# A change to a kernel

A Trainium2 kernel in raw Bass. Each change is traced through the code before it is run; then its result is given, and at the end why.

## The inputs

From the reference program:

~~~python
kernel_name = 'mk_adaln_ffn_d2_seqx_r8_1f5007'
~~~

The reference program's inputs, by name, type and shape:

~~~text
x: float32 [64, 32, 512]
cond_128: float32 [64, 128]
fside_S_0: float32 [32]
L0_cond_weight: float32 [32, 8, 9]
L0_cond_c_weight: float32 [32, 128]
L0_ffn_weight: float32 [512, 512]
L1_cond_W0: float32 [128, 128]
L1_cond_b0: float32 [128]
L1_cond_W1: float32 [128, 128]
L1_cond_b1: float32 [128]
L1_cond_W2: float32 [128, 8]
L1_cond_b2: float32 [8]
L1_cond_weight: float32 [8, 32, 32, 1]
L1_cond_bias_k: float32 [8, 32]
L1_ffn_kernel: bool [512, 512]
L1_ffn_scale: float32 []
~~~

## The kernel

This version passes the check below. Parts that the changes do not touch are left out, as marked.

~~~python
from contextlib import ExitStack
import concourse.bass as bass
from concourse import mybir
P = 128
F32 = mybir.dt.float32
F32R = mybir.dt.float32r
F16 = mybir.dt.float16
U8 = mybir.dt.uint8
ALU = mybir.AluOpType
ACT = mybir.ActivationFunctionType
AX_X = mybir.AxisListType.X
QMAX = 127.0
HALF_BIAS = 1536.0
ROUND = 1.5 * 2.0 ** 23 + 0x6600
TINY = 1.2e-38
def adaln_ffn(nc, x, cond, fside, conv_w, cond_w, ffn0_w, w0, b0, w1, b1, w2, b2, mix_w, mix_b,
              ffn1_w, ffn1_scale, out):
    B, C, L = x.shape
    D = cond.shape[1]
    _, CG, TAPS = conv_w.shape
    G = C // CG
    NK = w2.shape[1]
    NB = P // C
    NT = B // NB
    LC = L // P
    PAD = TAPS // 2
    SH = 2
    MS = (TAPS + 1) // SH
    CH = C // 2
    GH = G // 2
    NR = P // (CH * SH)
    HL = L // SH
    XW = L + 2 * PAD
    OL = P // C
    OH = C // OL
    NQ = B * C // 512
    NX = 2
    NX1 = 6
    NH = 3
    WARM = (9, 3, 4)
    assert D == P and CH * SH == C and NR == 4 and MS * SH == TAPS + 1 and NT == 16 and NQ == 4
    x_rows = x.rearrange("b c l -> (b c) l")
    out_rows = out.rearrange("b c l -> (b c) l")
    with ExitStack() as ctx:
        def sb(name, shape, dt=F32):
            return ctx.enter_context(nc.sbuf_tensor(name, shape, dt))
        def sem(name):
            return ctx.enter_context(nc.semaphore(name))
        ident = sb("ident", [P, P])
        ident_h = sb("ident_h", [P, P], F16)
        ones = sb("ones", [P, P])
        ones_r = sb("ones_r", [2, P], F32R)
        ones_h = sb("ones_h", [P, 512], F16)
        half_col = sb("half_col", [P, 1])
        table_col = sb("table_col", [P, 2])
# ... lines 56 to 58 left out
        low_high = sb("low_high", [P, 2])
        ident_p = sb("ident_p", [P, P], F16)
        conv_raw = sb("conv_raw", [C, CG, TAPS])
        conv_spread = sb("conv_spread", [C, SH, MS, G, CG, SH])
        conv_st = sb("conv_st", [P, MS, CH, SH])
        fside_row = sb("fside_row", [1, C])
        fside_rep = sb("fside_rep", [1, 2, NB, CH, SH])
        bias_col = sb("bias_col", [P, 2, NT])
        cond_raw = sb("cond_raw", [B, D])
        cond_w_raw = sb("cond_w_raw", [C, D])
        cond_T = sb("cond_T", [D, B])
        cond_wT = sb("cond_wT", [D, 2, NB, CH, SH])
        q_raw = sb("q_raw", [P, LC, L])
        q_round = sb("q_round", [P, LC, L])
        q_max = sb("q_max", [P, 3, LC])
        q_inv = sb("q_inv", [P, LC])
        wq = sb("wq", [P, LC, L], F16)
        w_scale = sb("w_scale", [P, L])
# ... lines 77 to 89 left out
        att_s = sb("att_s", [B, 4])
        att_T = sb("att_T", [NK, B])
        aggb = sb("aggb", [B, 2, C], F32R)
        aggb_row = sb("aggb_row", [2, B * C], F32R)
        aggb_bc = sb("aggb_bc", [P, NT, P])
        mix = sb("mix", [P, NT, P])
        agg_sb = sb("agg_sb", [P, OH * B])
        xs = sb("xs", [P, NX, 2, NB, XW])
        ysb = sb("ysb", [P, 4, 2, HL])
        row_max = sb("row_max", [P, 2, 2, 2])
        row_swap = sb("row_swap", [P, 2, 2, 2])
        row_both = sb("row_both", [P, 2, 2, 2])
        c_scale = sb("c_scale", [P, 2, 2, 2])
# ... lines 103 to 113 left out
        z_lo = sb("z_lo", [P, NH, L], F32R)
        res = sb("res", [P, 4, L])
        ps = ctx.enter_context(nc.psum_tensor("ps", [P, 8, 512], F32))
        Y = [ps[:, r, :] for r in range(NR)]
        TURN, ACC, Z, FIN = ps[:, 4, :], ps[:, 5, :], ps[:, 6, :], ps[:, 7, :]
        SMALL = Z
        QTURN = [ACC, TURN]
        WSC = ps[:, 2:4, 256:512]
        IDLE = FIN[:, 0:256]
        warm_set = sem("warm_set"); pads_set = sem("pads_set"); consts_set = sem("consts_set")
        ident_part = sem("ident_part"); ident_ready = sem("ident_ready"); ident_h_ready = sem("ident_h_ready")
        mask_part = sem("mask_part"); mask_ready = sem("mask_ready"); fold_ready = sem("fold_ready"); gelu_table = sem("gelu_table")
        rowm_part = sem("rowm_part"); rowm_ready = sem("rowm_ready"); low_high_ready = sem("low_high_ready")
        mix_zeroed = sem("mix_zeroed"); sign_ready = sem("sign_ready"); spread_zeroed = sem("spread_zeroed")
        cond_in = sem("cond_in"); cond_w_in = sem("cond_w_in"); conv_in = sem("conv_in"); fside_in = sem("fside_in")
        q_in = [sem(f"q_in{a}") for a in range(LC)]
        sign_in = sem("sign_in"); scale_in = sem("scale_in")
        w0_in = sem("w0_in"); b0_in = sem("b0_in"); w1_in = sem("w1_in"); b1_in = sem("b1_in")
        w2_in = sem("w2_in"); b2_in = sem("b2_in"); mixk_in = sem("mixk_in"); mixb_in = sem("mixb_in")
        cond_turned = sem("cond_turned"); cond_copied = sem("cond_copied")
        spread_ready = sem("spread_ready"); conv_turned = sem("conv_turned"); conv_copied = sem("conv_copied")
        ctx_ready = sem("ctx_ready"); fside_copied = sem("fside_copied"); bias_copied = sem("bias_copied")
        h_mm = sem("h_mm"); h_ready = sem("h_ready")
        logits_mm = sem("logits_mm"); soft_step = sem("soft_step"); exp_ready = sem("exp_ready")
        att_ready = sem("att_ready"); att_turned = sem("att_turned"); att_copied = sem("att_copied")
        aggb_mm = sem("aggb_mm"); aggb_hi = sem("aggb_hi"); aggb_lo = sem("aggb_lo"); aggb_rows = sem("aggb_rows")
        agg_mm = sem("agg_mm"); agg_copied = sem("agg_copied"); agg_in = sem("agg_in"); agg_spread = sem("agg_spread"); bc_mm = sem("bc_mm"); bc_copied = sem("bc_copied")
        q_maxima = sem("q_maxima"); q_scales = sem("q_scales"); q_floored = sem("q_floored")
        q_inverted = sem("q_inverted"); q_rounded = sem("q_rounded"); q_turned = sem("q_turned")
        wq_ready = sem("wq_ready"); wsc_mm = sem("wsc_mm"); wsc_ready = sem("wsc_ready")
        x_in = [[[sem(f"x_in{s}{q}{h}") for h in range(2)] for q in range(2)] for s in range(NX)]
        xr_in = [sem(f"xr_in{s}") for s in range(4)]
        stored = [sem(f"stored{s}") for s in range(4)]
        conv_done = sem("conv_done"); y_ready = sem("y_ready"); max_done = sem("max_done")
# ... lines 148 to 153 left out
        res_ready = sem("res_ready")
        def need(eng, s, value):
            if value > 0:
                eng.wait_ge(s, value)
        def slot(t):
            return t // 4 % NX
        def mix_block(b, ol):
            return mix[C * b:C * (b + 1), :, C * b + ol:C * (b + 1):OL]
        def agg_block(b, ol, src=FIN):
            return src[C * ol:C * (ol + 1), :].rearrange("p (o t b) -> p b t o", o=OH, b=NB)[:, b]
        def load_shift(eng, t, s):
            q, h = t // 2 % 2, t % 2
            eng.dma_start(xs[64 * h + s:64 * (h + 1):SH, slot(t), q, :, PAD - s:PAD - s + L],
                          x[NB * t:NB * (t + 1)].rearrange("b c l -> c b l")).then_inc(x_in[slot(t)][q][h], 16)
        block = ctx.enter_context(nc.Block())
        @block.sync
        def _(sp):
            def load_x(t, s):
                need(sp, conv_done, t // 2 - 2 * NX + 1)
                load_shift(sp, t, s)
            def load_rows(t):
                need(sp, x1_ready, t - 3)
                sp.dma_start(xr[:, t % 4, :], x_rows[P * t:P * (t + 1), :]).then_inc(xr_in[t % 4], 16)
            def store(t):
                sp.wait_ge(res_ready, t + 1)
                sp.dma_start(out_rows[P * t:P * (t + 1), :], res[:, t % 4, :]).then_inc(stored[t % 4], 16)
            sp.wait_ge(pads_set, 2)
            load_x(0, 0)
            load_x(0, 1)
            for a in range(LC):
                if a == 2:
                    sp.wait_ge(x_in[0][0][0], 32)
                sp.dma_start(q_raw[:, a, :], ffn0_w[P * a:P * (a + 1), :]).then_inc(q_in[a], 16)
            sp.wait_ge(q_in[0], 16)
            load_x(2, 0)
            sp.wait_ge(q_in[1], 16)
            load_x(2, 1)
            sp.wait_ge(q_in[2], 16)
            load_x(3, 0)
            sp.wait_ge(q_in[3], 16)
            load_x(3, 1)
            sp.wait_ge(x_in[0][1][0], 32)
            load_rows(0)
            sp.dma_start(sign_raw[:], ffn1_w.rearrange("(a p) f -> p a f", p=P)).then_inc(sign_in, 16)
            sp.wait_ge(x_in[0][1][1], 32)
            load_rows(1)
            sp.dma_start(scale_col[:], ffn1_scale.partition_broadcast(P)).then_inc(scale_in, 16)
            sp.wait_ge(xr_in[0], 16)
            load_x(4, 0)
            sp.wait_ge(sign_in, 16)
            load_x(4, 1)
            sp.wait_ge(xr_in[1], 16)
            load_x(5, 0)
            load_x(5, 1)
            sp.wait_ge(x_in[1][0][0], 32)
            load_rows(2)
            load_rows(3)
            sp.wait_ge(x_in[1][0][1], 32)
            load_x(6, 0)
            sp.wait_ge(xr_in[2], 16)
            load_x(6, 1)
            sp.wait_ge(xr_in[3], 16)
            load_x(7, 0)
            load_x(7, 1)
            for t in range(4, NT + 5):
                if t + 4 < NT:
                    load_x(t + 4, 0)
                    load_x(t + 4, 1)
                if t < NT:
                    load_rows(t)
                if 0 <= t - 5 < NT:
                    store(t - 5)
            for s in range(4):
                sp.wait_ge(stored[s], 16 * (NT // 4))
        @block.tensor
        def _(pe):
            def warm(n, out):
                for _ in range(n):
                    pe.matmul(out, ones_h[:, 0:P], ones_h[:, 0:out.shape[-1]], start=True, stop=True)
            def hidden1():
                pe.wait_ge(w0_in, 16)
                pe.matmul(SMALL[:, 0:B], w0_sb[:], cond_T[:, 0:B], start=True, stop=True).then_inc(h_mm, 1)
            def hidden2():
                pe.wait_ge(h_ready, 1)
                pe.wait_ge(w1_in, 16)
                pe.matmul(SMALL[:, B:2 * B], w1_sb[:], hid[:, 0, :], start=True, stop=True).then_inc(h_mm, 1)
            def logits():
                pe.wait_ge(h_ready, 2)
                pe.wait_ge(w2_in, 16)
                pe.matmul(SMALL[0:B, 2 * B:2 * B + NK], hid[:, 1, :], w2_sb[:], start=True, stop=True)\
                  .then_inc(logits_mm, 1)
            def ffn0_weights(a):
                pe.wait_ge(q_rounded, a + 1)
                need(pe, wq_ready, a - 1)
                for ih in range(2):
                    for p in range(2):
                        first = 4 * P * ih + 2 * p
                        mm = pe.transpose(QTURN[a % 2].bitcast(F16)[:, P * (2 * ih + p):P * (2 * ih + p + 1)],
                                          q_round[:, a, :].bitcast(F16)[:, first:first + 4 * P - 3:4], ident_h[:])
                mm.then_inc(q_turned, 1)
            def ffn0_scales():
                pe.wait_ge(q_scales, 2)
                for a in range(LC):
                    mm = pe.matmul(WSC[:, a // 2, P * (a % 2):P * (a % 2 + 1)],
                                   q_max[:, 1, a:a + 1].to_broadcast([P, P]), ident[:],
                                   start=True, stop=True)
                mm.then_inc(wsc_mm, 1)
            def attention():
                pe.wait_ge(att_ready, 1)
                pe.transpose(SMALL[0:NK, 3 * B:4 * B], att[:, 2, :], ident[0:B, 0:B]).then_inc(att_turned, 1)
            def mixing_weights():
                pe.wait_ge(att_copied, 1)
                pe.wait_ge(mixk_in, 16)
                pe.wait_ge(mixb_in, 16)
                pe.matmul(SMALL[0:B, 4 * B:4 * B + C], att_T[:], mixb[:], start=True, stop=True).then_inc(aggb_mm, 1)
                for h in range(OH):
                    mm = pe.matmul(FIN[:, B * h:B * (h + 1)],
                                   mixk[:, OL * h:OL * (h + 1), :].rearrange("k o c -> k (o c)"), att_T[:],
                                   start=True, stop=True)
                mm.then_inc(agg_mm, 1)
            def spread_bias(n, last_turn):
                pe.wait_ge(aggb_rows, 32)
                pe.wait_ge(consts_set, 3)
                if n == 0:
                    pe.wait_ge(agg_copied, 2)
                else:
                    pe.wait_ge(xq_ready, last_turn + 1)
                pe.matmul(FIN if n == 0 else TURN, ones_r[:], aggb_row[:, 512 * n:512 * (n + 1)], start=True, stop=True).then_inc(bc_mm, 1)
            def conv_inputs(n, qs):
                for q in qs:
                    for h in range(2):
                        pe.wait_ge(x_in[n % NX][q][h], 32 * (n // NX + 1))
                need(pe, y_ready, 2 * (4 * n + 2 * qs[0]))
            def conv_step(n, qs, m):
                for r in range(NR):
                    for j in range(NB):
                        mm = pe.matmul(Y[r][C * j:C * (j + 1), HL * qs[0]:HL * (qs[-1] + 1)],
                                       conv_st[C * r:C * (r + 1), m].rearrange("k o p -> k (o p)"),
                                       xs[C * r:C * (r + 1), n % NX, qs[0]:qs[-1] + 1, j, SH * m:SH * m + L - 1:SH],
                                       start=(m == 0), stop=(m == MS - 1), tile_position=(C * r, C * j))
                return mm
            def conv(n, qs):
                conv_inputs(n, qs)
                for m in range(MS):
                    mm = conv_step(n, qs, m)
                mm.then_inc(conv_done, 1)
            def turn_tile(t):
                pe.wait_ge(quant_done, t + 1)
                need(pe, xq_ready, t)
                if t in (4, 5, 6):
                    pe.wait_ge(bc_copied, t - 2)
                for g in range(2):
                    for ih in range(2):
                        first = 2 * P * ih
                        turned = TURN[:, 2 * P * ih:2 * P * (ih + 1)].rearrange("i (p j g o) -> i g p j o", p=SH, j=NB, g=2)
                        mm = pe.matmul(turned[:, g], rounded[:, t % 4, g, :].bitcast(F16)[:, first:first + 2 * P:2],
                                       ident_p[:], start=True, stop=True)
                mm.then_inc(turn_done, 1)
            def ffn0_tile(t):
                pe.wait_ge(xq_ready, t + 1)
                need(pe, delta_ready, t)
                for c in range(LC):
                    mm = pe.matmul(ACC, xq[:, t % 2, P * c:P * (c + 1)], wq[:, c, :], start=(c == 0), stop=(c == LC - 1))
                mm.then_inc(ffn0_done, 1)
            def mix_tile(t):
                pe.wait_ge(x1_ready, t + 1)
                need(pe, z_ready, t)
                for c in range(LC):
                    mm = pe.matmul(Z[:, P * c:P * (c + 1)], x1[:, t % NX1, P * c:P * (c + 1)], mix[:, t, :],
                                   start=True, stop=True)
                mm.then_inc(mix_done, 1)
            def ffn1_tile(t):
                pe.wait_ge(hi_ready, t + 1)
                need(pe, res_ready, t)
                for c in range(LC):
                    pe.matmul(FIN, z_hi[:, t % NH, P * c:P * (c + 1)], sign[:, c, :], start=(c == 0), stop=False)
                pe.wait_ge(lo_ready, t + 1)
                for c in range(LC):
                    mm = pe.matmul(FIN, z_lo[:, t % NH, P * c:P * (c + 1)], sign[:, c, :], start=False,
                                   stop=(c == LC - 1))
                mm.then_inc(ffn1_done, 1)
            pe.wait_ge(warm_set, 1)
            warm(WARM[0], ACC)
            pe.wait_ge(fold_ready, 1)
            pe.wait_ge(spread_ready, SH * SH)
            for p in range(SH):
                for m in range(MS):
                    at = CH * (MS * p + m)
                    mm = pe.matmul(FIN[0:2 * C, at:at + CH], conv_spread[:, p, m].rearrange("o g c s -> o (g c s)"), fold[:],
                                   start=True, stop=True)
            mm.then_inc(conv_turned, 1)
            pe.wait_ge(ident_ready, 1)
            pe.wait_ge(cond_in, 16)
            pe.wait_ge(cond_w_in, 16)
            pe.transpose(TURN[:, 0:B], cond_raw[:], ident[0:B, 0:B])
            pe.transpose(TURN[:, B:B + C], cond_w_raw[:], ident[0:C, 0:C]).then_inc(cond_turned, 1)
            warm(WARM[1], ACC)
            pe.wait_ge(conv_copied, 2)
            conv_inputs(0, [0])
            conv_step(0, [0], 0)
            pe.wait_ge(cond_copied, 3)
            hidden1()
            conv_step(0, [0], 1)
            pe.wait_ge(fside_copied, 2)
            for g in range(2):
                at = 256 + B * g
                pe.matmul(FIN[:, at:at + B],
                          cond_wT[:, g].rearrange("d j o p -> d (j o p)"),
                          cond_T[:], start=True, stop=False)
                mm = pe.matmul(FIN[:, at:at + B],
                               fside_rep[:, g].rearrange("a j o p -> a (j o p)"),
                               ones[0:1, 0:B], start=False, stop=True)
            mm.then_inc(ctx_ready, 1)
            conv_step(0, [0], 2)
            conv_step(0, [0], 3)
            hidden2()
            conv_step(0, [0], 4).then_inc(conv_done, 1)
            pe.wait_ge(ident_h_ready, 2)
            pe.wait_ge(bias_copied, 1)
            ffn0_weights(0)
            logits()
            warm(WARM[2], IDLE)
            ffn0_weights(1)
            warm(WARM[2], IDLE)
            ffn0_weights(2)
            warm(WARM[2], IDLE)
            pe.wait_ge(y_ready, 4)
            ffn0_scales()
            ffn0_weights(3)
            attention()
            conv_inputs(0, [1])
            pe.wait_ge(wsc_ready, 1)
            conv_step(0, [1], 0)
            mixing_weights()
            conv_step(0, [1], 1)
            conv_step(0, [1], 2)
            pe.wait_ge(wq_ready, LC)
            turn_tile(0)
            conv_step(0, [1], 3)
            conv_step(0, [1], 4).then_inc(conv_done, 1)
            ffn0_tile(0)
            turn_tile(1)
            ffn0_tile(1)
            pe.wait_ge(agg_copied, 2)
            pe.wait_ge(agg_spread, 2 * NB)
            spread_bias(0, 1)
            mix_tile(0)
            pe.wait_ge(bc_copied, 1)
            pe.wait_ge(sign_ready, 1)
            for t in range(4, NT + 5):
                if t % 2 == 0 and t < NT:
# ... lines 405 to 416 left out
        def _(dve):
# ... lines 418 to 420 left out
            dve.memset(conv_spread[:].rearrange("o p m g c s -> o (p m g c s)"), 0.0).then_inc(spread_zeroed, 1)
            dve.memset(ones[:], 1.0).then_inc(consts_set, 1)
            dve.memset(ones_r[:].bitcast(F32), 1.0).then_inc(consts_set, 1)
            dve.memset(half_col[:], -HALF_BIAS).then_inc(consts_set, 1)
            def conv_weights():
                dve.wait_ge(ident_ready, 1)
                dve.tensor_tensor(fold[:], ident[0:C, 0:CH], ident[0:C, CH:C], ALU.add).then_inc(fold_ready, 1)
                dve.wait_ge(mask_ready, 1)
                dve.wait_ge(conv_in, 16)
                dve.wait_ge(spread_zeroed, 1)
                for p in range(SH):
# ... lines 432 to 439 left out
            def conv_copy():
                dve.wait_ge(conv_turned, 1)
                for h in range(2):
                    dve.tensor_copy(conv_st[64 * h:64 * (h + 1)],
                                    FIN[0:2 * C, 0:SH * MS * CH].rearrange("k (p m o) -> k m o p", p=SH, m=MS))\
                       .then_inc(conv_copied, 1)
            def conv_bias():
                dve.wait_ge(ctx_ready, 1)
                for j in range(NB):
                    rows = slice(C * j, C * (j + 1))
                    last = dve.tensor_copy(bias_col[rows], FIN[rows, 256:256 + 2 * B].rearrange("r (g t j) -> r j g t", g=2, j=NB)[:, j])
                last.then_inc(bias_copied, 1)
            def ffn0_maximum(a):
                dve.wait_ge(q_in[a], 16)
                dve.tensor_reduce(q_max[:, 0, a:a + 1], q_raw[:, a, :], AX_X, ALU.max, apply_absolute_value=True)\
                   .then_inc(q_maxima, 1)
            def ffn0_inverses(h):
                a = slice(2 * h, 2 * h + 2)
                dve.wait_ge(q_maxima, 2 * h + 2)
                dve.tensor_scalar(q_max[:, 2, a], q_max[:, 0, a], 1.0 / QMAX, TINY, ALU.mult, ALU.max).then_inc(q_floored, 1)
                dve.tensor_scalar(q_max[:, 1, a], q_max[:, 0, a], 1.0 / QMAX, None, ALU.mult).then_inc(q_scales, 1)
                dve.wait_ge(q_floored, h + 1)
                dve.reciprocal(q_inv[:, a], q_max[:, 2, a]).then_inc(q_inverted, 1)
            def ffn0_scales():
                dve.wait_ge(wsc_mm, 1)
                dve.tensor_copy(w_scale[:].rearrange("p (h f) -> p h f", h=2), WSC).then_inc(wsc_ready, 1)
            def softmax_first():
                dve.wait_ge(logits_mm, 1)
                dve.wait_ge(b2_in, 16)
                dve.tensor_tensor(att[:, 0, :], SMALL[0:B, 2 * B:2 * B + NK], b2_rows[:], ALU.add).then_inc(soft_step, 1)
                dve.wait_ge(soft_step, 1)
                dve.tensor_reduce(att_s[:, 0:1], att[:, 0, :], AX_X, ALU.max).then_inc(soft_step, 1)
                dve.wait_ge(soft_step, 2)
                dve.tensor_scalar(att_s[:, 1:2], att_s[:, 0:1], -1.0, None, ALU.mult).then_inc(soft_step, 1)
            def softmax_second():
                dve.wait_ge(exp_ready, 1)
                dve.reciprocal(att_s[:, 3:4], att_s[:, 2:3]).then_inc(soft_step, 1)
                dve.wait_ge(soft_step, 4)
                dve.tensor_scalar(att[:, 2, :], att[:, 1, :], att_s[:, 3:4], None, ALU.mult).then_inc(att_ready, 1)
            def attention_copy():
                dve.wait_ge(att_turned, 1)
                dve.tensor_copy(att_T[:], SMALL[0:NK, 3 * B:4 * B]).then_inc(att_copied, 1)
            def mixed_bias():
                dve.wait_ge(aggb_mm, 1)
                dve.tensor_copy(aggb[:, 0, :], SMALL[0:B, 4 * B:4 * B + C]).then_inc(aggb_hi, 1)
                dve.wait_ge(aggb_hi, 1)
                dve.tensor_tensor(aggb[:, 1, :], SMALL[0:B, 4 * B:4 * B + C], aggb[:, 0, :].bitcast(F32), ALU.subtract)\
                   .then_inc(aggb_lo, 1)
            def mixing_weights():
                dve.wait_ge(mix_zeroed, 1)
                dve.wait_ge(agg_mm, 1)
                for b in range(NB):
                    last = dve.tensor_copy(mix_block(b, OL - 1), agg_block(b, OL - 1))
                last.then_inc(agg_copied, 1)
            def maxima(t):
                q, h = t // 2 % 2, t % 2
                dve.wait_ge(y_ready, 2 * t + 2)
                need(dve, quant_done, t - 3)
                dve.tensor_reduce(row_max[:, q, h, :], ysb[:, t % 4], AX_X, ALU.max, apply_absolute_value=True)\
                   .then_inc(max_done, 1)
            def scales(t, n):
                q, hs = t // 2 % 2, slice(t % 2, t % 2 + n)
                flat = lambda a: a[:, q, hs, :].rearrange("r h g -> r (h g)")
                done = t + n
                dve.wait_ge(max_done, done)
                dve.stream_shuffle(flat(row_swap), flat(row_max), [i ^ 1 for i in range(32)]).then_inc(swap_done, n)
                dve.wait_ge(swap_done, done)
                dve.scalar_tensor_tensor(out=flat(row_both), in0=flat(row_max), scalar=QMAX * TINY, in1=flat(row_swap),
                                         op0=ALU.max, op1=ALU.max).then_inc(both_done, n)
                dve.wait_ge(both_done, done)
                dve.tensor_scalar(flat(c_scale), flat(row_both), 1.0 / QMAX, None, ALU.mult).then_inc(cscale_done, n)
                dve.wait_ge(cscale_done, done)
                dve.reciprocal(flat(c_inv), flat(c_scale)).then_inc(cinv_done, n)
                dve.stream_shuffle(flat(n_scale), flat(c_scale), [2 * (i % 16) for i in range(32)]).then_inc(nscale_done, n)
                dve.wait_ge(nscale_done, done)
                dve.tensor_scalar(n_high[:, q, hs], n_scale[:, q, hs, 1], low_high[:, 1:2], None, ALU.mult)\
                   .then_inc(nhigh_done, n)
                dve.wait_ge(nhigh_done, done)
                dve.scalar_tensor_tensor(out=a_scale[:, t:t + n], in0=n_scale[:, q, hs, 0], scalar=low_high[:, 0:1],
                                         in1=n_high[:, q, hs], op0=ALU.mult, op1=ALU.add).then_inc(ascale_done, n)
            def dequantise(t):
                dve.wait_ge(ffn0_done, t + 1)
                dve.wait_ge(ascale_done, t + 1)
                need(dve, x1_ready, t - 1)
                dve.scalar_tensor_tensor(out=delta[:, t % 2, :], in0=ACC, scalar=a_scale[:, t:t + 1],
                                         in1=w_scale[:], op0=ALU.mult, op1=ALU.mult).then_inc(delta_ready, 1)
            def mix_bias(t):
                dve.wait_ge(mix_done, t + 1)
                dve.wait_ge(bc_copied, t // 4 + 1)
                need(dve, hi_ready, t - 1)
                need(dve, lo_ready, t - 1)
                dve.tensor_tensor(z[:, t % 2, :].rearrange("p (c r) -> p c r", c=LC),
                                  Z.rearrange("p (c r) -> p c r", c=LC),
                                  aggb_bc[:, t:t + 1, :].to_broadcast([P, LC, P]), ALU.add).then_inc(z_ready, 1)
            def result(t):
                dve.wait_ge(ffn1_done, t + 1)
                need(dve, stored[t % 4], 16 * (t // 4))
                dve.scalar_tensor_tensor(out=res[:, t % 4, :], in0=FIN, scalar=scale_col[:, 0:1],
                                         in1=x1[:, t % NX1, :], op0=ALU.mult, op1=ALU.add).then_inc(res_ready, 1)
            conv_weights()
            conv_copy()
            dve.wait_ge(cond_turned, 1)
            dve.tensor_copy(cond_T[:], TURN[:, 0:B]).then_inc(cond_copied, 1)
            for g in range(2):
                own = TURN[:, B + CH * g:B + CH * (g + 1)]
                dve.tensor_copy(cond_wT[:, g],
                                own.unsqueeze(1).unsqueeze(3).to_broadcast([D, NB, CH, SH])).then_inc(cond_copied, 1)
            dve.wait_ge(fside_in, 16)
            for g in range(2):
                own = fside_row[:, CH * g:CH * (g + 1)]
                dve.tensor_copy(fside_rep[:, g], own.unsqueeze(1).unsqueeze(3).to_broadcast([1, NB, CH, SH])).then_inc(fside_copied, 1)
            conv_bias()
            dve.wait_ge(rowm_ready, 1)
            dve.tensor_reduce(low_high[:], row_mask[:].rearrange("r (k h) -> r h k", h=2), AX_X, ALU.add)\
               .then_inc(low_high_ready, 1)
            dve.wait_ge(low_high_ready, 1)
            ffn0_maximum(0)
            ffn0_maximum(1)
            ffn0_inverses(0)
            ffn0_maximum(2)
            ffn0_maximum(3)
            ffn0_inverses(1)
            softmax_first()
            maxima(0)
            maxima(1)
            ffn0_scales()
            scales(0, 2)
            softmax_second()
            attention_copy()
            mixed_bias()
            mixing_weights()
            maxima(2)
            maxima(3)
            scales(2, 2)
            dequantise(0)
# ... lines 575 to 585 left out
                if t % 2 == 0 and t < NT:
                    maxima(t + 1)
                if 2 <= t - 2 < NT:
                    dequantise(t - 2)
        @block.scalar
        def _(act):
            act.dma_start(conv_raw[:], conv_w).then_inc(conv_in, 16)
            act.wait_ge(pads_set, 2)
            load_shift(act, 1, 0)
            load_shift(act, 1, 1)
            act.dma_start(cond_raw[:], cond).then_inc(cond_in, 16)
            act.dma_start(cond_w_raw[:], cond_w).then_inc(cond_w_in, 16)
            act.dma_start(w0_sb[:], w0).then_inc(w0_in, 16)
            act.dma_start(b0_col[:], b0.rearrange("(c a) -> c a", a=1)).then_inc(b0_in, 16)
            act.dma_start(w1_sb[:], w1).then_inc(w1_in, 16)
            act.dma_start(b1_col[:], b1.rearrange("(c a) -> c a", a=1)).then_inc(b1_in, 16)
            act.wait_ge(consts_set, 3)
            act.activation(table_col[:, 0:1], half_col[:], ACT.Gelu).then_inc(gelu_table, 1)
            def hidden(n, bias_in, bias):
                act.wait_ge(h_mm, n + 1)
                act.wait_ge(bias_in, 16)
                act.activation(hid[:, n, :], SMALL[:, B * n:B * (n + 1)], ACT.Gelu, bias=bias).then_inc(h_ready, 1)
            def ffn0_weights(a):
                act.wait_ge(q_turned, a + 1)
                act.activation(wq[:, :, P * a:P * (a + 1)],
                               QTURN[a % 2].bitcast(F16)[:, 0:L].rearrange("p (c f) -> p c f", c=LC),
                               ACT.Identity, bias=half_col[:, 0:1]).then_inc(wq_ready, 1)
            def exponentials():
                act.wait_ge(soft_step, 3)
                act.activation(att[:, 1, :], att[:, 0, :], ACT.Exp, bias=att_s[:, 1:2],
                               accum_out=att_s[:, 2:3]).then_inc(exp_ready, 1)
            def mixing_weights():
                act.wait_ge(mix_zeroed, 1)
                act.wait_ge(agg_mm, 1)
                act.activation(agg_sb[0:2 * C], FIN[0:2 * C], ACT.Copy).then_inc(agg_in, 1)
                for b in range(NB):
                    last = act.activation(mix_block(b, OL - 2), agg_block(b, OL - 2), ACT.Copy)
                last.then_inc(agg_copied, 1)
            def spread_bias(n):
                act.wait_ge(bc_mm, n + 1)
                act.activation(aggb_bc[:, 4 * n:4 * (n + 1), :].rearrange("p t r -> p (t r)"), FIN if n == 0 else TURN, ACT.Copy)\
                   .then_inc(bc_copied, 1)
            def convolved(t, g):
                act.wait_ge(conv_done, t // 2 + 1)
                act.wait_ge(bias_copied, 1)
                need(act, quant_done, t - 3)
                act.activation(ysb[:, t % 4, g, :], Y[2 * (t % 2) + g][:, HL * (t // 2 % 2):HL * (t // 2 % 2 + 1)],
                               ACT.Identity, bias=bias_col[:, g, t:t + 1]).then_inc(y_ready, 1)
            def quantised(t):
                act.wait_ge(turn_done, t + 1)
                need(act, ffn0_done, t - 1)
                act.activation(xq[:, t % 2, :], TURN, ACT.Identity, bias=half_col[:, 0:1])\
                   .then_inc(xq_ready, 1)
            def high_part(t):
                act.wait_ge(z_ready, t + 1)
                need(act, ffn1_done, t - NH + 1)
                act.activation(z_hi[:, t % NH, :], z[:, t % 2, :], ACT.Copy).then_inc(hi_ready, 1)
            hidden(0, b0_in, b0_col[:, 0:1])
            hidden(1, b1_in, b1_col[:, 0:1])
            convolved(0, 0)
            convolved(0, 1)
            ffn0_weights(0)
            convolved(1, 0)
            convolved(1, 1)
            ffn0_weights(1)
            ffn0_weights(2)
            exponentials()
            ffn0_weights(3)
            quantised(0)
            mixing_weights()
            quantised(1)
            convolved(2, 0)
            convolved(2, 1)
            convolved(3, 0)
            convolved(3, 1)
            spread_bias(0)
# ... lines 662 to 678 left out
        def _(pool):
            nc.gpsimd.memset(ident[:], 0.0).then_inc(ident_part, 1)
            pool.wait_ge(ident_part, 1)
            nc.gpsimd.affine_select(out=ident[:], in_=ident[:], compare_op=ALU.not_equal, fill=1.0, base=0,
                                    pattern=[[-1, P]], channel_multiplier=1).then_inc(ident_ready, 1)
            nc.gpsimd.memset(group_mask[:], 1.0).then_inc(mask_part, 1)
            pool.wait_ge(mask_part, 1)
            nc.gpsimd.affine_select(out=group_mask[:], in_=group_mask[:], compare_op=ALU.is_ge, fill=0.0, base=0,
                                    pattern=[[-CG, G]], channel_multiplier=1).then_inc(mask_part, 1)
# ... lines 688 to 704 left out
            nc.gpsimd.affine_select(out=row_mask[:], in_=row_mask[:], compare_op=ALU.is_ge, fill=0.0,
                                    base=CH - 1, pattern=[[CH, 2 * NR]], channel_multiplier=-1).then_inc(rowm_ready, 1)
            nc.gpsimd.memset(mix[:], 0.0).then_inc(mix_zeroed, 1)
            for a in range(LC):
                pool.wait_ge(q_inverted, a // 2 + 1)
                nc.gpsimd.tensor_scalar(q_round[:, a, :], q_raw[:, a, :], q_inv[:, a:a + 1], ROUND, ALU.mult, ALU.add)\
                  .then_inc(q_rounded, 1)
            def quantise(t):
                q, h = t // 2 % 2, t % 2
                pool.wait_ge(cinv_done, t + 1)
                pool.wait_ge(y_ready, 2 * t + 2)
                need(pool, turn_done, t - 3)
                for g in range(2):
                    last = nc.gpsimd.tensor_scalar(rounded[:, t % 4, g, :], ysb[:, t % 4, g, :], c_inv[:, q, h, g:g + 1], ROUND,
                                                   ALU.mult, ALU.add)
                last.then_inc(quant_done, 1)
            def first_sum(t):
                pool.wait_ge(delta_ready, t + 1)
                pool.wait_ge(xr_in[t % 4], 16 * (t // 4 + 1))
                need(pool, res_ready, t - NX1 + 1)
                nc.gpsimd.tensor_tensor(x1[:, t % NX1, :], xr[:, t % 4, :], delta[:, t % 2, :], ALU.add)\
                  .then_inc(x1_ready, 1)
            def low_part(t):
                pool.wait_ge(hi_ready, t + 1)
                need(pool, ffn1_done, t - NH + 1)
                nc.gpsimd.tensor_tensor(z_lo[:, t % NH, :], z[:, t % 2, :], z_hi[:, t % NH, :].bitcast(F32), ALU.subtract)\
                  .then_inc(lo_ready, 1)
            quantise(0)
            quantise(1)
            pool.wait_ge(mix_zeroed, 1)
            pool.wait_ge(agg_in, 1)
            pool.wait_ge(quant_done, 2)
            for ol in range(OL - 2):
                for b in range(NB):
                    need(pool, agg_spread, NB * ol + b)
                    nc.gpsimd.tensor_copy(mix_block(b, ol), agg_block(b, ol, agg_sb)).then_inc(agg_spread, 1)
            pool.wait_ge(agg_spread, 2 * NB)
            pool.wait_ge(aggb_lo, 1)
            for h in range(2):
                pool.dma_start(aggb_row[h:h + 1, :].bitcast(F32).rearrange("a (b o) -> a b o", b=B),
                               aggb[:, h, :].bitcast(F32)).then_inc(aggb_rows, 16)
            pool.wait_ge(sign_in, 16)
            nc.gpsimd.tensor_scalar(sign[:], sign_raw[:], 2.0, -1.0, ALU.mult, ALU.add).then_inc(sign_ready, 1)
            quantise(2)
            quantise(3)
# ... lines 750 to 759 left out
_INS = ['x', 'cond_128', 'fside_S_0', 'L0_cond_weight', 'L0_cond_c_weight', 'L0_ffn_weight', 'L1_cond_W0',
        'L1_cond_b0', 'L1_cond_W1', 'L1_cond_b1', 'L1_cond_W2', 'L1_cond_b2', 'L1_cond_weight',
        'L1_cond_bias_k', 'L1_ffn_kernel', 'L1_ffn_scale']
def kernel(**inputs):
# ... lines 764 to 769 left out
    for name in _INS:
# ... lines 771 to 776 left out
        args.append(nc.dram_tensor(f"in_{name}_dram", a.shape, _mybir.dt.from_np(a.dtype), kind="ExternalInput").ap())
    out = nc.dram_tensor("out_0_dram", arrays["in_x_dram"].shape, _mybir.dt.float32, kind="ExternalOutput").ap()
# ... lines 779 to 782 left out
~~~

## The check

Each version is built for the chip and then run in the instruction-level simulator with its race detector on. The run must end, and the outputs must be finite and agree with the reference within bounds. A version can fail by a data race, a semaphore race, a deadlock, NaN or inf, wrong values, a read of memory that it has not written, or a refusal by the build. The simulator fills memory that was never written with NaN and refuses most reads of bytes that still belong to an earlier tile. The race detector takes semaphore waits and drains, with what follows from them, as order. Queue order serves between TensorE's matmuls and transposes, except in the row-tile case below; on another engine it does not order a compute instruction's write after an earlier compute instruction's read, whatever the distance. It also counts as data races, when nothing orders them, two engines on one PSUM bank and 32-partition quadrant, reads included; two matmuls from different row tiles of one tiling mode into one bank and quadrant; and two Pool instructions in which different Q7 cores both read or both write the same 16 partitions, the cores being counted from each operand's start partition. A wait on an engine's compute instruction covers its earlier compute instructions. Most reads of SBUF or PSUM bytes last written under another tensor's name are refused, padding included.

## Change 1, to the kernel above

~~~diff
--- before.py
+++ after.py
@@ -37,7 +37,7 @@
     NX = 2
     NX1 = 6
     NH = 3
-    WARM = (9, 3, 4)
+    WARM = (9, 9, 3, 6)
     assert D == P and CH * SH == C and NR == 4 and MS * SH == TAPS + 1 and NT == 16 and NQ == 4
     x_rows = x.rearrange("b c l -> (b c) l")
     out_rows = out.rearrange("b c l -> (b c) l")
@@ -62,12 +62,12 @@
         conv_spread = sb("conv_spread", [C, SH, MS, G, CG, SH])
         conv_st = sb("conv_st", [P, MS, CH, SH])
         fside_row = sb("fside_row", [1, C])
-        fside_rep = sb("fside_rep", [1, 2, NB, CH, SH])
+        fside_rep = sb("fside_rep", [1, C, SH])
         bias_col = sb("bias_col", [P, 2, NT])
         cond_raw = sb("cond_raw", [B, D])
         cond_w_raw = sb("cond_w_raw", [C, D])
         cond_T = sb("cond_T", [D, B])
-        cond_wT = sb("cond_wT", [D, 2, NB, CH, SH])
+        cond_wT = sb("cond_wT", [D, C, SH])
         q_raw = sb("q_raw", [P, LC, L])
         q_round = sb("q_round", [P, LC, L])
         q_max = sb("q_max", [P, 3, LC])
@@ -93,7 +93,7 @@
         aggb_row = sb("aggb_row", [2, B * C], F32R)
         aggb_bc = sb("aggb_bc", [P, NT, P])
         mix = sb("mix", [P, NT, P])
-        agg_sb = sb("agg_sb", [P, OH * B])
+        agg_sb = sb("agg_sb", [C, OH * B])
         xs = sb("xs", [P, NX, 2, NB, XW])
         ysb = sb("ysb", [P, 4, 2, HL])
         row_max = sb("row_max", [P, 2, 2, 2])
@@ -117,9 +117,8 @@
         Y = [ps[:, r, :] for r in range(NR)]
         TURN, ACC, Z, FIN = ps[:, 4, :], ps[:, 5, :], ps[:, 6, :], ps[:, 7, :]
         SMALL = Z
-        QTURN = [ACC, TURN]
+        QTURN = [ACC, TURN, FIN, ACC]
         WSC = ps[:, 2:4, 256:512]
-        IDLE = FIN[:, 0:256]
         warm_set = sem("warm_set"); pads_set = sem("pads_set"); consts_set = sem("consts_set")
         ident_part = sem("ident_part"); ident_ready = sem("ident_ready"); ident_h_ready = sem("ident_h_ready")
         mask_part = sem("mask_part"); mask_ready = sem("mask_ready"); fold_ready = sem("fold_ready"); gelu_table = sem("gelu_table")
@@ -134,7 +133,7 @@
         spread_ready = sem("spread_ready"); conv_turned = sem("conv_turned"); conv_copied = sem("conv_copied")
         ctx_ready = sem("ctx_ready"); fside_copied = sem("fside_copied"); bias_copied = sem("bias_copied")
         h_mm = sem("h_mm"); h_ready = sem("h_ready")
-        logits_mm = sem("logits_mm"); soft_step = sem("soft_step"); exp_ready = sem("exp_ready")
+        logits_mm = sem("logits_mm"); soft_step = sem("soft_step"); exp_ready = sem("exp_ready"); exp_table = sem("exp_table")
         att_ready = sem("att_ready"); att_turned = sem("att_turned"); att_copied = sem("att_copied")
         aggb_mm = sem("aggb_mm"); aggb_hi = sem("aggb_hi"); aggb_lo = sem("aggb_lo"); aggb_rows = sem("aggb_rows")
         agg_mm = sem("agg_mm"); agg_copied = sem("agg_copied"); agg_in = sem("agg_in"); agg_spread = sem("agg_spread"); bc_mm = sem("bc_mm"); bc_copied = sem("bc_copied")
@@ -177,12 +176,15 @@
             def store(t):
                 sp.wait_ge(res_ready, t + 1)
                 sp.dma_start(out_rows[P * t:P * (t + 1), :], res[:, t % 4, :]).then_inc(stored[t % 4], 16)
+            sp.dma_start(conv_raw[:], conv_w).then_inc(conv_in, 16)
             sp.wait_ge(pads_set, 2)
             load_x(0, 0)
             load_x(0, 1)
             for a in range(LC):
+                if a == 1:
+                    sp.wait_ge(x_in[0][0][0], 32)
                 if a == 2:
-                    sp.wait_ge(x_in[0][0][0], 32)
+                    sp.wait_ge(x_in[0][0][1], 32)
                 sp.dma_start(q_raw[:, a, :], ffn0_w[P * a:P * (a + 1), :]).then_inc(q_in[a], 16)
             sp.wait_ge(q_in[0], 16)
             load_x(2, 0)
@@ -244,11 +246,11 @@
                   .then_inc(logits_mm, 1)
             def ffn0_weights(a):
                 pe.wait_ge(q_rounded, a + 1)
-                need(pe, wq_ready, a - 1)
+                need(pe, wq_ready, a - 2)
                 for ih in range(2):
                     for p in range(2):
                         first = 4 * P * ih + 2 * p
-                        mm = pe.transpose(QTURN[a % 2].bitcast(F16)[:, P * (2 * ih + p):P * (2 * ih + p + 1)],
+                        mm = pe.transpose(QTURN[a].bitcast(F16)[:, P * (2 * ih + p):P * (2 * ih + p + 1)],
                                           q_round[:, a, :].bitcast(F16)[:, first:first + 4 * P - 3:4], ident_h[:])
                 mm.then_inc(q_turned, 1)
             def ffn0_scales():
@@ -351,51 +353,58 @@
             pe.wait_ge(conv_copied, 2)
             conv_inputs(0, [0])
             conv_step(0, [0], 0)
-            pe.wait_ge(cond_copied, 3)
+            pe.wait_ge(cond_copied, 2)
             hidden1()
             conv_step(0, [0], 1)
-            pe.wait_ge(fside_copied, 2)
+            pe.wait_ge(fside_copied, 1)
             for g in range(2):
-                at = 256 + B * g
-                pe.matmul(FIN[:, at:at + B],
-                          cond_wT[:, g].rearrange("d j o p -> d (j o p)"),
-                          cond_T[:], start=True, stop=False)
-                mm = pe.matmul(FIN[:, at:at + B],
-                               fside_rep[:, g].rearrange("a j o p -> a (j o p)"),
-                               ones[0:1, 0:B], start=False, stop=True)
+                for j in range(NB):
+                    pe.matmul(FIN[C * j:C * (j + 1), 256 + NT * g:256 + NT * (g + 1)],
+                              cond_wT[:, CH * g:CH * (g + 1)].rearrange("d o p -> d (o p)"),
+                              cond_T[:, j:B:NB], start=True, stop=False, tile_position=(0, C * j))
+                for j in range(NB):
+                    mm = pe.matmul(FIN[C * j:C * (j + 1), 256 + NT * g:256 + NT * (g + 1)],
+                                   fside_rep[:, CH * g:CH * (g + 1)].rearrange("a o p -> a (o p)"),
+                                   ones[0:1, 0:NT], start=False, stop=True, tile_position=(0, C * j))
             mm.then_inc(ctx_ready, 1)
             conv_step(0, [0], 2)
+            hidden2()
             conv_step(0, [0], 3)
-            hidden2()
             conv_step(0, [0], 4).then_inc(conv_done, 1)
+            logits()
             pe.wait_ge(ident_h_ready, 2)
+            warm(WARM[2], ACC)
+            ffn0_weights(0)
+            warm(WARM[2], TURN)
+            ffn0_weights(1)
             pe.wait_ge(bias_copied, 1)
-            ffn0_weights(0)
-            logits()
-            warm(WARM[2], IDLE)
-            ffn0_weights(1)
-            warm(WARM[2], IDLE)
+            warm(WARM[2], FIN)
             ffn0_weights(2)
-            warm(WARM[2], IDLE)
+            pe.wait_ge(wq_ready, 1)
+            warm(WARM[2], ACC)
+            ffn0_weights(3)
+            pe.wait_ge(wq_ready, 2)
+            warm(WARM[2], TURN)
+            attention()
             pe.wait_ge(y_ready, 4)
             ffn0_scales()
-            ffn0_weights(3)
-            attention()
+            pe.wait_ge(wq_ready, 3)
+            warm(WARM[2], TURN)
+            mixing_weights()
+            warm(WARM[3], TURN)
+            pe.wait_ge(wsc_ready, 1)
             conv_inputs(0, [1])
-            pe.wait_ge(wsc_ready, 1)
-            conv_step(0, [1], 0)
-            mixing_weights()
-            conv_step(0, [1], 1)
-            conv_step(0, [1], 2)
+            for m in range(MS - 2):
+                conv_step(0, [1], m)
             pe.wait_ge(wq_ready, LC)
             turn_tile(0)
-            conv_step(0, [1], 3)
-            conv_step(0, [1], 4).then_inc(conv_done, 1)
+            conv_step(0, [1], MS - 2)
+            conv_step(0, [1], MS - 1).then_inc(conv_done, 1)
             ffn0_tile(0)
             turn_tile(1)
             ffn0_tile(1)
             pe.wait_ge(agg_copied, 2)
-            pe.wait_ge(agg_spread, 2 * NB)
+            pe.wait_ge(agg_spread, NB)
             spread_bias(0, 1)
             mix_tile(0)
             pe.wait_ge(bc_copied, 1)
@@ -445,10 +454,7 @@
                        .then_inc(conv_copied, 1)
             def conv_bias():
                 dve.wait_ge(ctx_ready, 1)
-                for j in range(NB):
-                    rows = slice(C * j, C * (j + 1))
-                    last = dve.tensor_copy(bias_col[rows], FIN[rows, 256:256 + 2 * B].rearrange("r (g t j) -> r j g t", g=2, j=NB)[:, j])
-                last.then_inc(bias_copied, 1)
+                dve.tensor_copy(bias_col[:], FIN[:, 256:256 + 2 * NT].rearrange("r (g t) -> r g t", g=2)).then_inc(bias_copied, 1)
             def ffn0_maximum(a):
                 dve.wait_ge(q_in[a], 16)
                 dve.tensor_reduce(q_max[:, 0, a:a + 1], q_raw[:, a, :], AX_X, ALU.max, apply_absolute_value=True)\
@@ -488,8 +494,9 @@
             def mixing_weights():
                 dve.wait_ge(mix_zeroed, 1)
                 dve.wait_ge(agg_mm, 1)
-                for b in range(NB):
-                    last = dve.tensor_copy(mix_block(b, OL - 1), agg_block(b, OL - 1))
+                for ol in range(2, OL):
+                    for b in range(NB):
+                        last = dve.tensor_copy(mix_block(b, ol), agg_block(b, ol))
                 last.then_inc(agg_copied, 1)
             def maxima(t):
                 q, h = t // 2 % 2, t % 2
@@ -540,15 +547,9 @@
             conv_copy()
             dve.wait_ge(cond_turned, 1)
             dve.tensor_copy(cond_T[:], TURN[:, 0:B]).then_inc(cond_copied, 1)
-            for g in range(2):
-                own = TURN[:, B + CH * g:B + CH * (g + 1)]
-                dve.tensor_copy(cond_wT[:, g],
-                                own.unsqueeze(1).unsqueeze(3).to_broadcast([D, NB, CH, SH])).then_inc(cond_copied, 1)
+            dve.tensor_copy(cond_wT[:], TURN[:, B:B + C].unsqueeze(2).to_broadcast([D, C, SH])).then_inc(cond_copied, 1)
             dve.wait_ge(fside_in, 16)
-            for g in range(2):
-                own = fside_row[:, CH * g:CH * (g + 1)]
-                dve.tensor_copy(fside_rep[:, g], own.unsqueeze(1).unsqueeze(3).to_broadcast([1, NB, CH, SH])).then_inc(fside_copied, 1)
-            conv_bias()
+            dve.tensor_copy(fside_rep[:], fside_row[:].unsqueeze(2).to_broadcast([1, C, SH])).then_inc(fside_copied, 1)
             dve.wait_ge(rowm_ready, 1)
             dve.tensor_reduce(low_high[:], row_mask[:].rearrange("r (k h) -> r h k", h=2), AX_X, ALU.add)\
                .then_inc(low_high_ready, 1)
@@ -556,16 +557,17 @@
             ffn0_maximum(0)
             ffn0_maximum(1)
             ffn0_inverses(0)
+            conv_bias()
             ffn0_maximum(2)
             ffn0_maximum(3)
             ffn0_inverses(1)
             softmax_first()
             maxima(0)
+            softmax_second()
             maxima(1)
+            attention_copy()
+            scales(0, 2)
             ffn0_scales()
-            scales(0, 2)
-            softmax_second()
-            attention_copy()
             mixed_bias()
             mixing_weights()
             maxima(2)
@@ -589,12 +591,11 @@
                     dequantise(t - 2)
         @block.scalar
         def _(act):
-            act.dma_start(conv_raw[:], conv_w).then_inc(conv_in, 16)
+            act.dma_start(cond_raw[:], cond).then_inc(cond_in, 16)
+            act.dma_start(cond_w_raw[:], cond_w).then_inc(cond_w_in, 16)
             act.wait_ge(pads_set, 2)
             load_shift(act, 1, 0)
             load_shift(act, 1, 1)
-            act.dma_start(cond_raw[:], cond).then_inc(cond_in, 16)
-            act.dma_start(cond_w_raw[:], cond_w).then_inc(cond_w_in, 16)
             act.dma_start(w0_sb[:], w0).then_inc(w0_in, 16)
             act.dma_start(b0_col[:], b0.rearrange("(c a) -> c a", a=1)).then_inc(b0_in, 16)
             act.dma_start(w1_sb[:], w1).then_inc(w1_in, 16)
@@ -608,7 +609,7 @@
             def ffn0_weights(a):
                 act.wait_ge(q_turned, a + 1)
                 act.activation(wq[:, :, P * a:P * (a + 1)],
-                               QTURN[a % 2].bitcast(F16)[:, 0:L].rearrange("p (c f) -> p c f", c=LC),
+                               QTURN[a].bitcast(F16)[:, 0:L].rearrange("p (c f) -> p c f", c=LC),
                                ACT.Identity, bias=half_col[:, 0:1]).then_inc(wq_ready, 1)
             def exponentials():
                 act.wait_ge(soft_step, 3)
@@ -617,9 +618,9 @@
             def mixing_weights():
                 act.wait_ge(mix_zeroed, 1)
                 act.wait_ge(agg_mm, 1)
-                act.activation(agg_sb[0:2 * C], FIN[0:2 * C], ACT.Copy).then_inc(agg_in, 1)
+                act.activation(agg_sb[:], FIN[0:C], ACT.Copy).then_inc(agg_in, 1)
                 for b in range(NB):
-                    last = act.activation(mix_block(b, OL - 2), agg_block(b, OL - 2), ACT.Copy)
+                    last = act.activation(mix_block(b, 1), agg_block(b, 1), ACT.Copy)
                 last.then_inc(agg_copied, 1)
             def spread_bias(n):
                 act.wait_ge(bc_mm, n + 1)
@@ -642,17 +643,18 @@
                 act.activation(z_hi[:, t % NH, :], z[:, t % 2, :], ACT.Copy).then_inc(hi_ready, 1)
             hidden(0, b0_in, b0_col[:, 0:1])
             hidden(1, b1_in, b1_col[:, 0:1])
+            act.activation(table_col[:, 1:2], half_col[:], ACT.Exp).then_inc(exp_table, 1)
             convolved(0, 0)
             convolved(0, 1)
-            ffn0_weights(0)
+            exponentials()
             convolved(1, 0)
             convolved(1, 1)
+            ffn0_weights(0)
             ffn0_weights(1)
             ffn0_weights(2)
-            exponentials()
             ffn0_weights(3)
+            mixing_weights()
             quantised(0)
-            mixing_weights()
             quantised(1)
             convolved(2, 0)
             convolved(2, 1)
@@ -734,11 +736,10 @@
             pool.wait_ge(mix_zeroed, 1)
             pool.wait_ge(agg_in, 1)
             pool.wait_ge(quant_done, 2)
-            for ol in range(OL - 2):
-                for b in range(NB):
-                    need(pool, agg_spread, NB * ol + b)
-                    nc.gpsimd.tensor_copy(mix_block(b, ol), agg_block(b, ol, agg_sb)).then_inc(agg_spread, 1)
-            pool.wait_ge(agg_spread, 2 * NB)
+            for b in range(NB):
+                need(pool, agg_spread, b)
+                nc.gpsimd.tensor_copy(mix_block(b, 0), agg_block(b, 0, agg_sb)).then_inc(agg_spread, 1)
+            pool.wait_ge(agg_spread, NB)
             pool.wait_ge(aggb_lo, 1)
             for h in range(2):
                 pool.dma_start(aggb_row[h:h + 1, :].bitcast(F32).rearrange("a (b o) -> a b o", b=B),
~~~

### Trace

**Step 1. Hunks.** The asserts give C=32, NB=4, OL=4, B=64, OH=8, CH=16, MS=5; LC=4 from `q_in[3]`.
- `WARM` becomes (9,9,3,6).
- `fside_rep` becomes [1,32,2], `cond_wT` [128,32,2], `agg_sb` [32,512].
- `QTURN` = banks 5,4,7,5; `IDLE` removed; semaphore `exp_table` added.
- SP issues the `conv_raw` load; new waits on `x_in[0][0][0]` (a=1) and `x_in[0][0][1]` (a=2).
- PE `ffn0_weights`: `wq_ready` wait a-2, output `QTURN[a]`.
- PE main: bias matmuls per column tile into FIN; `hidden2` and `logits` earlier; warms into ACC, TURN, FIN; `agg_spread` wait 4.
- DVE: one-copy `conv_bias`, moved later; `mixing_weights` takes ol=2,3; single copies for `cond_wT`, `fside_rep`; reordering.
- ACT: DMA order; `QTURN[a]`; `agg_sb` from `FIN[0:C]`, ol=1; extra Exp; reordering.
- Pool: ol=0 only, four copies.

**Step 2. Counts.** `cond_copied` now gets 2 increments, and PE needs 2. `fside_copied` gets 1, and PE needs 1. `agg_spread` gets 4; Pool and PE need NB=4. `agg_copied` gets 1 from DVE and 1 from ACT, and is awaited only at the full 2. `x_in[0][0][1]` reaches 32 from ACT's two `load_shift(act, 1, s)`, which depend only on `pads_set`. `exp_table` is never awaited. All counts agree.

**Step 3. Bias matmuls.** For g=0, j=0..3: output `FIN[32j:32j+32, 256:272]`, stationary [128,32], moving `cond_T[:, j:64:4]` with 16 columns. The Trainium skill, "PSUM — Partial Sum Buffer", says a starting matmul clears the bits of the bank only in the quadrants it writes. Each j has its own quadrant, so the `fside_rep` matmuls accumulate on set bits. g=1 starts in columns 272:288 after g=0 has finished, and clearing bits leaves g=0's data. The `conv_step` calls before and after these matmuls use banks 0–3. Column 16g+t in quadrant j holds batch 4t+j, which is what `bias_col[:, g, t]` held through the old `(g t j)` view. Both matmul kinds sit at row 0, so no two row tiles meet. FIN columns 0:160 were read by `conv_copy`, covered by `pe.wait_ge(conv_copied, 2)`. The single DVE copy reads 128×32 values, all written.

**Step 4. `hidden2` and `logits` in bank 6.** `hidden2` waits `h_ready>=1`, after ACT's read in `hidden(0)`. `logits` waits `h_ready>=2`. DVE's `softmax_first` reads after `logits_mm`, which follows both ACT reads. Ordered.

**Step 5. QTURN banks.**
- a=0: warm and transposes into ACC, with no earlier reader.
- a=1: `warm(WARM[2], TURN)` overwrites what DVE copied for `cond_T` and `cond_wT`; `cond_copied>=2` precedes it.
- a=2: FIN is written after `pe.wait_ge(bias_copied, 1)`, so `conv_bias` has finished reading.
- a=3: ACC again, after `pe.wait_ge(wq_ready, 1)`, ACT's read of a=0.
- The TURN warms follow `wq_ready>=2`, ACT's read of a=1.
- PE `mixing_weights` writes FIN after `wq_ready>=3`, ACT's read of a=2.
- `ffn0_tile(0)` writes ACC after `wq_ready>=4`.

Each reuse has its wait.

**Step 6. Is there a cycle?** PE needs `wq_ready>=1` before a=3. ACT reaches `ffn0_weights(0)` after `convolved(0,*)`, `exponentials` and `convolved(1,*)`. These need `conv_done>=1`, `bias_copied` and `soft_step>=3`. `softmax_first` needs `logits_mm`, issued before any weight transpose. `conv_bias` follows `ffn0_inverses(0)`, which needs only `q_in[0..1]`. DVE `maxima(0)` needs `y_ready>=2` (ACT before `exponentials`); `softmax_second` needs `exp_ready`; `maxima(1)` needs `y_ready>=4`. `attention_copy` needs `att_turned`; PE's `attention` needs `att_ready` and `wq_ready>=2`, neither depending on later DVE work. DVE `ffn0_scales` needs `wsc_mm`, which PE issues after `y_ready>=4`. ACT `mixing_weights` needs `agg_mm`, issued after `att_copied` and `wq_ready>=3`. Pool's `quantise(0..1)` needs `scales(0,2)` only. No cycle forms in the printed lines.

**Step 7. Bank 6 and banks 2–3 later.** `attention` writes SMALL after `att_ready`, which follows DVE's logits read. The `aggb` matmul follows `att_copied`. `mixed_bias` reads after `aggb_mm`; the FIN matmuls issued behind it use bank 7. `WSC` is written after `y_ready>=4`, which covers ACT's reads of Y[2] and Y[3]. The second convolution follows `wsc_ready`. These close.

**Step 8. FIN readers after `agg_mm`: do ACT and DVE meet in one quadrant?** `agg_block(b, ol)` reads partitions 32·ol to 32·ol+32 for every b. ACT reads `FIN[0:C]` (quadrant 0) and ol=1 (quadrant 1). DVE reads ol=2 and ol=3 (quadrants 2 and 3). The quadrants are disjoint, which the same PSUM page treats as safe within one bank. `spread_bias(0)` rewrites FIN after `agg_copied>=2`. ACT's increment on its last copy also covers its earlier `FIN[0:C]` read. Closed.

**Step 9. Writes into `mix`.** `mix_block(b, ol)` writes partitions 32b.., columns 32b+ol with step 4, so the ol values are disjoint elements. All writers follow `mix_zeroed`. The union is ol 0 (Pool), 1 (ACT), 2–3 (DVE), complete before `mix_tile(0)` through `agg_copied>=2` and `agg_spread>=4`. Pool reads `agg_block(b, 0, agg_sb)` = `agg_sb[0:32]`, fully written by ACT and ordered by `agg_in`. The Pool copies are chained by `need(pool, agg_spread, b)`. The first follows `quant_done>=2`, and the later DMAs follow `agg_spread>=4`.

**Step 10. TURN at `turn_tile(0)`.** ACT `quantised(0)` reads after `turn_done>=1`. The warms into TURN precede those matmuls in the TensorE queue, and the Trainium skill, "TensorE: Matmul & The Clock Gate", says matmuls start and end in program order. Nothing reads the warm output.

**Step 11. The added Exp on ACT.** It reads `half_col` (set before `consts_set>=3`, already awaited) and writes `table_col[:, 1:2]`, a different element from the Gelu's column 0. exp(-1536) is 0, finite. Does anything else write column 1? No printed line does; ACT lines 662 to 678 are left out and are not guessed at. `exponentials` now sits between the convolved calls. It reads `att[:,0]` after `soft_step>=3`, which is unchanged.

**Step 12. DMAs and removed waits.** `conv_in`, `cond_in` and `cond_w_in` each still get one DMA of 16; the readers in `conv_weights` are partly left out, but `dve.wait_ge(conv_in, 16)` is printed. `convolved` keeps its own `bias_copied` wait. DVE `scales(0,2)` waits `max_done>=2`. DVE `maxima(2)` and `dequantise(0)` keep their waits. SBUF use shrinks.

**Step 13. Weighing.** No printed access lacks an order, counts match and no cycle forms. The riskiest new access is FIN serving as bias output, warm target, `QTURN[2]` and mixing output in turn. It is closed by `pe.wait_ge(bias_copied, 1)` and `pe.wait_ge(wq_ready, 3)`. The remaining risk lies in the left-out lines and in the tiled bias matmuls. The forecast is a pass.

Verdict before the run: it passes the check (chance of passing: 80 in 100).

### Result

The version passed the check. It also gave the right result on a Trainium2 chip.

## Why change 1 passed

A near version failed with a data race:

~~~text
PsumBankConflict: PSUM bank conflict (core 0): Activation READ(ps) and the earlier DVE READ(ps) both use PSUM bank 7, partitions 64-95, and nothing orders them: the earlier instruction is DVE instruction #53 and engine Activation is only synchronized with DVE instructions through #37.
Prior Instruction I-1560 : DVE TensorCopy out=[dt.float32@mix_set+65570:[[2048, 32], [128, 16], [4, 8]]] in=[dt.float32@ps_set+265729:[[4096, 32], [4, 16], [64, 8]]]  update:S[agg_copied]++1
Current Instruction I-1924 : ACT Activation out=[dt.float32@mix_set+131138:[[2048, 32], [128, 16], [4, 8]]] in=[dt.float32@ps_set+265730:[[4096, 32], [4, 16], [64, 8]], 0, 1, 0] func=ActivationFunctionType.Copy 
~~~

From that version to this one:

~~~diff
--- before.py
+++ after.py
@@ -495,8 +495,7 @@
                 dve.wait_ge(mix_zeroed, 1)
                 dve.wait_ge(agg_mm, 1)
-                for b in range(NB):
-                    dve.tensor_copy(mix_block(b, OL - 1), agg_block(b, OL - 1))
-                for b in range(NB // 2):
-                    last = dve.tensor_copy(mix_block(b, OL - 2), agg_block(b, OL - 2))
+                for ol in range(2, OL):
+                    for b in range(NB):
+                        last = dve.tensor_copy(mix_block(b, ol), agg_block(b, ol))
                 last.then_inc(agg_copied, 1)
             def maxima(t):
@@ -622,7 +621,5 @@
                 act.activation(agg_sb[:], FIN[0:C], ACT.Copy).then_inc(agg_in, 1)
                 for b in range(NB):
-                    act.activation(mix_block(b, 1), agg_block(b, 1), ACT.Copy)
-                for b in range(NB // 2, NB):
-                    last = act.activation(mix_block(b, OL - 2), agg_block(b, OL - 2), ACT.Copy)
+                    last = act.activation(mix_block(b, 1), agg_block(b, 1), ACT.Copy)
                 last.then_inc(agg_copied, 1)
             def spread_bias(n):
~~~

The easiest place to break was the evacuation of `FIN` (PSUM bank 7) after `agg_mm`. ScalarE and VectorE both start on `wait_ge(agg_mm, 1)`, and no wait orders one after the other. The rule comes from the check and from the Trainium skill, "PSUM — Partial Sum Buffer": two engines on one bank and 32-partition quadrant collide, reads against reads included, while different quadrants of one bank run clean.

`agg_block(b, ol)` reads `src[C * ol:C * (ol + 1), :]`, so with C = 32 the quadrant is set by `ol` alone, and `b` only selects columns. Here VectorE runs `for ol in range(2, OL)` (partitions 64–127). ScalarE reads `FIN[0:C]` and `agg_block(b, 1)` (partitions 0–63). Each quadrant has one reading engine.

The near version split `ol = OL - 2 = 2` by `b`: VectorE took b = 0, 1 and ScalarE took b = 2, 3. Both then read partitions 64–95 of bank 7, as the message states for I-1560 (DVE, updating `agg_copied`, so the last copy, b = 1) and I-1924 (ACT, b = 2 by its offset). Their `ps` offsets, 265729 and 265730, differ by one column. Disjoint columns do not help, and the message and the skill page agree on this.

The trace in hindsight. No step's conclusion is found false. Two details are loose: in step 1 the asserts only tie MS to TAPS, and MS = 5 follows from the last call `conv_step(0, [0], 4)`; in step 6 `quantise` also waits on `y_ready`, which is harmless because `maxima` has already waited on it before `scales(0, 2)`. Step 8 decided it: the quadrant of `agg_block(b, ol)` depends on `ol` only, with ScalarE on quadrants 0–1 and VectorE on 2–3. The near version failed at exactly this place. The pass, with the right result on the chip, settles the doubts of step 13 about the tiled bias matmuls and the left-out lines. Steps 6, 11 and 12 rested partly on left-out lines (the rest of the ScalarE program, `conv_weights`) and said so. Step 13 ranked the serial reuse of `FIN` as riskiest; the near run points to its concurrent readers instead.

To carry over. When a change redistributes the copies out of one PSUM bank between ScalarE and VectorE with no wait between them, work out the partition range that each engine reads. Each 32-partition quadrant must belong to one engine, because a split by columns inside a quadrant still collides.
